# A change to a kernel

A Trainium2 kernel in raw Bass. Each change is traced through the code before it is run; then its result is given, and at the end why.

## The inputs

The reference program's inputs, by name, type and shape:

~~~text
L0_attn_inputs: float32 [1, 2048, 1024]
L0_attn_conv_w: float32 [3, 1024, 768]
L0_attn_conv_b: float32 [768]
L0_attn_wq: float32 [256, 16, 64]
L0_attn_bq: float32 [16, 64]
L0_attn_wk: float32 [256, 16, 64]
L0_attn_bk: float32 [16, 64]
L0_attn_wv: float32 [256, 16, 64]
L0_attn_bv: float32 [16, 64]
L0_attn_wo: float32 [16, 64, 256]
L0_attn_bo: float32 [256]
L0_attn_proj_w: float32 [256, 1024]
L0_attn_proj_b: float32 [1024]
L0_ffn_weight: float32 [1024, 1024]
L0_ffn_bias: float32 [1024]
L0_ffn_gate_w: float32 [8, 1024]
L0_ffn_in_channel_scale: float32 [8, 1024]
L0_ffn_out_channel_scale: float32 [8, 1024]
~~~

## The kernel

This version passes the check below. Parts that the changes do not touch are left out, as marked.

~~~python
from collections import namedtuple
from contextlib import ExitStack
import concourse.bass as bass
from concourse import mybir
F32 = mybir.dt.float32
F32R = mybir.dt.float32r
ALU = mybir.AluOpType
ACT = mybir.ActivationFunctionType
AX = mybir.AxisListType
P = 128
T = 2048
D = 1024
KD = D // P
E = 8
QROWS = 32
W = 256
WC = W // P
NCH = 3 * WC
TAPS = 3
H = 16
# ... lines 21 to 26 left out
HALF = 512
FTOK = 256
FT = FTOK // P
NG = T // FTOK
PIECES = [[], [0], [1], [2, 3]]
def wait(eng, sem, value):
    if not isinstance(value, int) or value > 0:
        eng.wait_ge(sem, value)
# ... lines 35 to 37 left out
def first_round(g):
    return isinstance(g, int) and g == 0
def early(g):
    return isinstance(g, int) and g < 2
def late(g):
# ... lines 43 to 49 stand in the diff
VectorSteps = namedtuple("VectorSteps", "start constants tile_stats mean_var stats normalise_tile normalise round_scales part_scales "
                                        "softmax scale low last_stats last_normalise differences body")
ScalarSteps = namedtuple("ScalarSteps", "copy_t sign_w copy_logits exponent copy_routing high copy_normed body")
TensorSteps = namedtuple("TensorSteps", "transposes logits logits_back routing in_scale normed body")
def feed_forward(nc, sems, set_up, turn, src, dst, w_t, bias, gate_t, ics, ocs, ident, X, conv, sb, banks):
# ... lines 55 to 63 stand in the diff
    l_full, l_copied, lt_full = sem("l_full"), sem("l_copied"), sem("lt_full")
# ... lines 65 to 71 left out
    y_stored = [sem(f"y_stored{p}") for p in range(2)]
# ... lines 73 to 79 left out
    wv = w_t.rearrange("(s k p) o -> s p k o", k=2, p=P)
# ... lines 81 to 88 left out
    ics3 = sb("ics3", [P, D], F32R)
    ocs3 = sb("ocs3", [P, D], F32R)
    hbias = sb("hbias", [P, D])
    gateT = sb("gateT", [P, (KD - 1) * E + QROWS])
    logT = sb("logT", [P, FTOK])
    four_to_one = sb("four_to_one", [P, E])
    rt4 = sb("rt4", [P, FT, P])
    rT = sb("rT", [P, 2, FTOK], F32R)
# ... lines 97 to 112 left out
        scale_rows = sb("ics_raw", [P, D])[:], sb("ocs_raw", [P, D])[:]
        rounded = sb("ics_hi", [P, D], F32R), sb("ocs_hi", [P, D], F32R)
# ... lines 115 to 177 left out
    def pool(pool):
# ... lines 179 to 199 left out
        def differences(g):
            quads = bass.ds(g * (FTOK // 4) + 1, FTOK // 4)
# ... lines 202 to 229 left out
    def vector(dve):
# ... lines 231 to 311 left out
        def low(g, p, k):
# ... lines 313 to 355 left out
        def differences(copied, first, count):
            quads = slice(first + 1, first + 1 + count)
# ... lines 358 to 399 left out
    def scalar(act):
        def copy_t(g, p, q):
            act.wait_ge(t_full, 4 * g + q + 1)
            wait(act, scaled, 8 * g - 16 + 2 * q + 2)
            bank = p_n if early(g) and q % 2 else p_t
            act.copy(xT[p][:, 2 * q:2 * q + 2, :], bank[:].rearrange("p (k t) -> p k t", k=2)).then_inc(t_copied, 1)
        def copy_logits(g):
            act.wait_ge(l_full, g + 1)
            act.copy(logT[:], p_r[:, 0:FTOK]).then_inc(l_copied, 1)
# ... lines 409 to 411 left out
        def copy_routing(g, p):
            act.wait_ge(r_full, g + 1)
            act.copy(rT[:, p, :], p_r[:, 0:FTOK]).then_inc(r_copied, 1)
        def high(g, p, k):
            act.wait_ge(scaled, 8 * g + k + 1)
# ... lines 417 to 423 stand in the diff
            k0 = c % 2 * 4
            bank = p_t if late(g) and c % 2 else p_n
            quads = bass.ds(g * (FTOK // 4) + (c // 2 * 32 + 1), 32)
            act.copy(Xp[:, k0:k0 + 4, :, quads], bank[:].rearrange("p (k s m) -> p k s m", k=4, s=4)).then_inc(n_copied, 1)
        def body(g, p):
            for q in range(4):
                act.wait_ge(o_full, 4 * g + q + 1)
                wait(act, m_scaled, 4 * g + q - 1)
# ... lines 432 to 570 left out
def first_phase(nc, sems, set_up, x, x1, w_t, bias, gate_t, ics, ocs, ident, X, conv):
    with ExitStack() as ctx:
        def sb(name, shape, dt=F32):
            if name == "w_raw":
                return nc.alloc_sbuf_tensor_at("f1_w_raw", shape, dt, offset=conv.at)
            return ctx.enter_context(nc.sbuf_tensor(f"f1_{name}", shape, dt))
        def ps(name, shape):
            return ctx.enter_context(nc.psum_tensor(f"f1_{name}", shape, F32))
        banks = tuple(ps(name, [P, HALF]) for name in ("p_t", "p_n", "p_r", "p_o")) + (ps("p_s", [P, 2, HALF]), ps("p_m", [P, 2, HALF]))
        first = feed_forward(nc, sems, set_up, 0, x, x1, w_t, bias, gate_t, ics, ocs, ident, X, conv, sb, banks)
# ... lines 581 to 683 left out
QUADS4 = T // 4
ROW = QUADS4 + 2
# ... lines 686 to 698 stand in the diff
            size = 4
            for n in shape[1:]:
                size *= n
            if offset is None:
                offset = self.end
                self.end += -(-size // 32) * 32
            return nc.alloc_sbuf_tensor_at(f"c_{name}", shape, dt, offset=offset)
        self.at = self.end = at
        self.vh = sb("vh", [P, 2, KD, QUADS4], F32R)
        self.vf = sb("vf", [P, 2, KD, QUADS4], F32, self.end)
# ... lines 709 to 737 stand in the diff
        j, c, h = n // (2 * NCH), n // 2 % NCH, n % 2
# ... lines 739 to 743 left out
        sp.dma_start(self.raw[:, h, taps, :], self.conv_w[c, h, :, taps, :]).then_inc(self.raw_loaded[h], 16)
# ... lines 745 to 755 left out
    def first_filter(self, dve, n, f):
        i, h = 2 * n + f, n % 2
        dve.wait_ge(self.outer_made, n + 1)
        if i >= RING:
# ... lines 760 to 766 stand in the diff
    shifted, plane_step = sem("shifted"), sem("plane_step")
# ... lines 768 to 774 stand in the diff
    vh, vf, vl, ring_f, ring, room, raw, Y = conv.vh, conv.vf, conv.vl, conv.ring_f, conv.ring, conv.room, conv.raw, conv.Y
    cb, ncb, used = conv.cb, conv.ncb, conv.used
    with ExitStack() as ctx:
        p_m = ctx.enter_context(nc.psum_tensor("c_p_m", [P, 2, 2, QUADS4], F32))
        p_u = ctx.enter_context(nc.psum_tensor("c_p_u", [P, 4, QUADS4], F32))
# ... lines 780 to 782 left out
        def plane(k, s, first=1):
# ... lines 784 to 787 left out
        def _(sp):
            sp.dma_start(cb[:], conv_b).then_inc(bias_loaded, 16)
            for n in range(2, PAIRS):
                conv.load(sp, n)
                if n == 4 * NCH + 3:
# ... lines 793 to 809 stand in the diff
                wait(pool, plane_step, 7 * k - 5)
                pool.tensor_tensor(room[:, 0], plane(k, 3, 0), plane(k, 1, 0), ALU.add).then_inc(shifted, 1)
                wait(pool, plane_step, 7 * k - 3)
                pool.tensor_tensor(room[:, 1], plane(k, 0, 2), plane(k, 0), ALU.subtract).then_inc(shifted, 1)
# ... lines 814 to 821 left out
        def _(act):
            def high(n, f):
                i, h = 2 * n + f, n % 2
                if n < 4 * NCH:
                    act.wait_ge(sum_made, i - 4 * NCH + 1)
                    source = p_u[:, 2 * h + f, :]
                else:
                    act.wait_ge(raw_loaded[h], 16 * (n // 2) + 16)
                    source = raw[:, h, 2 * f, :]
# ... lines 831 to 893 left out
            for n in range(4 * NCH + 2, PAIRS):
                for f in range(2):
                    high(n, f)
                if n % 2 and n >= 4 * NCH + 5:
# ... lines 898 to 903 stand in the diff
                w, r = plane(k, 3), plane(k, 2)
                dve.scalar_tensor_tensor(vf[:, 0, k, :], r, 2.0, w, ALU.mult, ALU.add).then_inc(data_ready, 1)
                dve.scalar_tensor_tensor(vf[:, 1, k, :], r, -2.0, w, ALU.mult, ALU.add).then_inc(data_ready, 1)
            def planes(k):
                done = 7 * k
                p0, p1, r, w = (plane(k, s) for s in range(4))
                dve.wait_ge(shifted, 2 * k + 2)
                wait(dve, plane_step, done)
                dve.scalar_tensor_tensor(p_u[:, 0, :], p1, -3.0, w, ALU.mult, ALU.add).then_inc(plane_step, 1)
                dve.scalar_tensor_tensor(p_u[:, 1, :], room[:, 0], 4.0, w, ALU.mult, ALU.add).then_inc(plane_step, 1)
                dve.scalar_tensor_tensor(p0, p0, -3.0, r, ALU.mult, ALU.add).then_inc(plane_step, 1)
                dve.scalar_tensor_tensor(r, r, -5.0, room[:, 1], ALU.mult, ALU.add).then_inc(plane_step, 1)
                dve.wait_ge(plane_step, done + 2)
                dve.scalar_tensor_tensor(p1, p1, -4.0, p_u[:, 1, :], ALU.mult, ALU.add).then_inc(plane_step, 1)
                dve.wait_ge(plane_step, done + 3)
                dve.tensor_tensor(w, p_u[:, 0, :], p0, ALU.subtract).then_inc(plane_step, 1)
                dve.tensor_tensor(p0, p_u[:, 0, :], p0, ALU.add).then_inc(plane_step, 1)
# ... lines 921 to 929 left out
            def finish(n, f):
# ... lines 931 to 933 left out
                else:
                    dve.wait_ge(filter_high, i - 4 * NCH + 1)
                    source = p_u[:, 2 * h + f, :] if n < 4 * NCH else raw[:, h, 2 * f, :]
# ... lines 937 to 1000 left out
            for n in range(4 * NCH, PAIRS):
# ... lines 1002 to 1011 left out
                if n % 2 and n >= 4 * NCH + 5:
                    m = (n - 4 * NCH - 5) // 2
# ... lines 1014 to 1019 stand in the diff
            conv.first_split_low(dve, NCH - 1)
        @block.tensor
        def _(pe):
            def bank_taken(n, f):
                if n < 2:
                    return
                if f == 0:
                    pe.wait_ge(first_taken, n - 1)
                elif n - 2 < NCH:
                    pe.wait_ge(second_taken, n - 1)
                elif n - 2 < 2 * NCH:
                    pe.wait_ge(first_taken, n - 1)
                else:
                    pe.wait_ge(y_final, n - 2 - 2 * NCH + 1)
            def product(n, h, f, q):
                j, c = n // NCH, n % NCH
                i, k = 4 * n + 2 * h + f, KQ * h + q
                slot, cols = i % RING, slice(q * P, q * P + P)
# ... lines 1038 to 1062 left out
GT = 4
GTOK = GT * P
AG = T // GTOK
QUADS = H // 4
# ... lines 1067 to 1071 left out
def general(first, last):
# ... lines 1073 to 1075 left out
    if not first:
        for n, u in enumerate((1, 3, 5, 7, 9, 11, 12, 13)):
            rounds[u].append(("proj", -1, n))
    after = [("wo", 0, m) for m in range(WC)]
# ... lines 1080 to 1091 stand in the diff
def number(g, first, last, step):
# ... lines 1093 to 1107 stand in the diff
    s_full, s_masked, s_max, s_bias, exp_done = sem("s_full"), sem("s_masked"), sem("s_max"), sem("s_bias"), sem("exp_done")
# ... lines 1109 to 1111 left out
    oo_hi, oo_lo = sem("oo_hi"), sem("oo_lo")
    x_loaded, x_biased, x_summed, x_stored = ([sem(f"{n}{t}") for t in range(GT)] for n in ("x_loaded", "x_biased", "x_summed", "x_stored"))
    x1v = x1.rearrange("(g t p) d -> g t p d", p=P, t=GT)
    x2v = x2.rearrange("(g t p) d -> g t p d", p=P, t=GT)
    with ExitStack() as ctx:
        def sb(name, shape, offset, dt=F32):
            return nc.alloc_sbuf_tensor_at(f"a_{name}", shape, dt, offset=conv.at + offset)
        def ps(name, shape):
            return ctx.enter_context(nc.psum_tensor(f"a_{name}", shape, F32))
        hi, lo = {}, {}
        for n, name in enumerate(WEIGHTS):
# ... lines 1123 to 1135 stand in the diff
        sums = sb("sums", [P, SLOTS, 4], 94272)
        start_cells = sb("start_cells", [P, 2], 94336)
        wp_raw = sb("wp_raw", [P, WC, D], 96256)
        lo["wp"] = sb("wp_lo", [P, WC, D], 96256, F32R)
        hi["wp"] = sb("wp_hi", [P, WC, D], 104448, F32R)
# ... lines 1141 to 1148 left out
        def second_sb(name, shape, dt=F32):
# ... lines 1150 to 1153 left out
            else:
# ... lines 1155 to 1157 left out
                small_at[0] += -(-size // 32) * 32
# ... lines 1159 to 1167 stand in the diff
        def parts(tensors):
            (lh, ll), (rh, rl) = tensors
            return ((lh, rh), (lh, rl), (ll, rh))
        def groups(eng, body):
            body(0, True, False)
            with eng.Fori(1, AG - 1) as g:
                body(g, False, False)
            body(AG - 1, False, True)
# ... lines 1176 to 1184 stand in the diff
                    sp.wait_ge(x_stored[n], 16 * before + 1)
                sp.dma_start(room, x1v[g, t]).then_inc(x_loaded[n], 16)
            def store_x(g, t):
                n, room, before = place(g, t)
                sp.wait_ge(x_summed[n], 2 * before + 2)
# ... lines 1190 to 1201 stand in the diff
                    for n in range(2):
                        sp.wait_ge(x_stored[n], 2 * 16 + 1)
                    s2.load_x(0, 0)
# ... lines 1205 to 1213 stand in the diff
                    store_x(g - 1, 0)
                    load_x(g - 1, 2)
# ... lines 1216 to 1229 stand in the diff
                s2.load_w(n)
            load_x(AG - 1, 0)
            load_x(AG - 1, 1)
            sp.wait_ge(pv_done, UNITS * AG)
# ... lines 1234 to 1236 left out
            sp.wait_ge(gen_full, number(AG - 1, False, True, ("wo", 0, WC - 1)) + 1)
# ... lines 1238 to 1250 left out
        def _(pool):
            s2 = second.pool(pool)
            pool.wait_ge(conv.first_taken, NCH)
            for a in range(4):
                rows = slice(32 * a, 32 * a + 32)
                wait(pool, mask_made, 3 * a)
                pool.memset(order[:], 0.0).then_inc(mask_made, 1)
                pool.wait_ge(mask_made, 3 * a + 1)
                pool.affine_select(out=order[:].rearrange("p (s m) -> p s m", s=4), in_=order[:].rearrange("p (s m) -> p s m", s=4),
                                   compare_op=ALU.is_ge, fill=MASKED, base=-(P - 1) * a,
                                   pattern=[[-1, 4], [-4, P // 4]], channel_multiplier=4).then_inc(mask_made, 1)
# ... lines 1262 to 1275 stand in the diff
                    add_bias(g - 1, 1)
                for u in range(UNITS):
                    pool.wait_ge(sum_inverted, UNITS * g + u + 1)
                    r = u % SLOTS
                    pool.tensor_tensor(s[:, r], s[:, r], sums[:, r].unsqueeze(2).broadcast_to([P, 4, P]),
# ... lines 1281 to 1286 stand in the diff
                    if last and u == 8:
                        s2.power(1)
                if last:
                    pool.wait_ge(s_full, UNITS * AG)
                    s2.zero_routing()
            groups(pool, body)
            for t in range(GT):
                add_bias(AG - 1, t)
            s2.power(2)
            s2.halve_bias()
            group_loop(pool, s2.body)
# ... lines 1298 to 1306 stand in the diff
                if what == "qk" and i % 2 == 0:
                    act.wait_ge(gen_full, count)
                    wait(act, s_full, UNITS * (g + offset) + 4 * (i // 4) - 4)
                    c = i // 2
                    act.activation(q[:, c // 2 % 2, c % 2, :], p, ACT.Identity, bias=bqs[:, c:c + 1]).then_inc(q_ready, 1)
                if what == "v":
                    act.wait_ge(gen_full, count)
                    wait(act, pv_done, UNITS * (g + offset))
                    act.copy(v[:, i // 2, i % 2 * HALF:i % 2 * HALF + HALF], p).then_inc(v_ready, 1)
                if what == "wo":
                    act.wait_ge(gen_full, count)
                    act.activation(oo[0][:, i, :], p, ACT.Identity, bias=bos[:, i:i + 1]).then_inc(oo_hi, 1)
            for c in range(NCH):
                conv.first_split_high(act, c)
# ... lines 1321 to 1329 stand in the diff
                for u in range(ROUNDS):
                    if u in TAKES_FIRST:
                        for step in rounds[u]:
                            n = number(g, first, last, step)
# ... lines 1334 to 1341 left out
                    if u not in TAKES_FIRST:
# ... lines 1343 to 1354 stand in the diff
                        s2.sign_w(0)
                        s2.sign_w(1)
                    if u >= V_LAG + 3 and (u - V_LAG - 3) % 4 == 0:
                        quad = (u - V_LAG - 3) // 4
                        act.wait_ge(pv_done, UNITS * g + 4 * quad + 4)
                        if not first:
                            act.wait_ge(gen_full, number(g, first, last, rounds[0][0]))
# ... lines 1362 to 1390 left out
        @block.vector
        def _(dve):
            s2 = second.vector(dve)
            for n in range(2):
# ... lines 1395 to 1404 stand in the diff
                if what == "qk" and i % 2 == 1:
                    dve.wait_ge(gen_full, count)
                    wait(dve, s_full, UNITS * (g + offset) + 4 * (i // 4) - 4)
                    c = i // 2
                    dve.tensor_scalar(kk[:, c // 2 % 2, c % 2, :], p, bks[:, c:c + 1], None, ALU.add).then_inc(k_ready, 1)
                if what == "wo":
                    dve.wait_ge(oo_hi, WC * (g + offset) + i + 1)
                    dve.scalar_tensor_tensor(oo[1][:, i, :], p, bos[:, i:i + 1], oo[0][:, i, :].bitcast(F32),
                                             ALU.add, ALU.subtract).then_inc(oo_lo, 1)
                if what == "proj":
                    n, room, before = place(g + offset, i // 2)
                    dve.wait_ge(gen_full, count)
                    dve.wait_ge(x_biased[n], before + 1)
                    cols = room[:, i % 2 * HALF:i % 2 * HALF + HALF]
                    dve.tensor_tensor(cols, p, cols, ALU.add).then_inc(x_summed[n], 1)
# ... lines 1420 to 1425 stand in the diff
                rounds, after = general(first, last)
                for u in range(ROUNDS):
                    if u < UNITS:
                        n, r = UNITS * g + u, u % SLOTS
                        dve.wait_ge(s_full, n + 1)
                        wait(dve, pt_full, n - SLOTS + 1)
# ... lines 1432 to 1434 left out
                        dve.tensor_reduce(sums[:, r], s[:, r], AX.X, ALU.max).then_inc(s_max, 1)
# ... lines 1436 to 1441 left out
                    for step in rounds[u]:
                        n = number(g, first, last, step)
                        take(g, n + 1, flat(first, last).index(step) % 2, step)
                    if T_LAG <= u < UNITS + T_LAG:
                        n, w = UNITS * g + u - T_LAG, u - T_LAG
# ... lines 1447 to 1455 stand in the diff
                                s2.tile_stats(h, h, (u - 6 * h) // 2)
# ... lines 1457 to 1464 left out
                    if u >= V_LAG + 3 and (u - V_LAG - 3) % 4 == 0:
                        quad = (u - V_LAG - 3) // 4
                        for i in range(2):
                            c = 2 * quad + i
                            dve.wait_ge(o_hi, KH * g + c + 1)
                            dve.scalar_tensor_tensor(oT[1][:, c, :], p_o[:, i, :], bvs[:, c:c + 1], oT[0][:, c, :].bitcast(F32),
                                                     ALU.add, ALU.subtract).then_inc(o_lo, 1)
                if first:
                    dve.wait_ge(wp_hi, 1)
                    dve.tensor_tensor(lo["wp"][:], wp_raw[:], hi["wp"][:].bitcast(F32), ALU.subtract).then_inc(wp_lo, 1)
# ... lines 1475 to 1493 left out
        def _(pe):
            s2 = second.tensor(pe)
            def bank_taken(g, step):
                what, offset, i = step
                g = g + offset
                if what == "qk":
                    wait(pe, k_ready if i % 2 else q_ready, 2 * QUADS * g + i // 2 + 1)
                if what == "v":
                    wait(pe, v_ready, 2 * GT * g + i + 1)
                if what == "wo":
                    wait(pe, oo_lo, WC * g + i + 1)
# ... lines 1505 to 1521 stand in the diff
                if what == "proj":
                    pe.wait_ge(oo_lo, WC * g + WC)
                    tokens, cols = slice(i // 2 * P, i // 2 * P + P), slice(i % 2 * HALF, i % 2 * HALF + HALF)
                    pairs = [(a[:, c, tokens], b[:, c, cols]) for c in range(WC) for a, b in parts((oo, (hi["wp"], lo["wp"])))]
                for n, (a, b) in enumerate(pairs):
                    if what == "wo" and n % 3 == 0:
                        pe.wait_ge(o_lo, KH * g + n // 3 + 1)
                    mm = pe.matmul(p_g[:, bank, :], a, b, start=n == 0, stop=n == len(pairs) - 1)
                mm.then_inc(gen_full, 1)
# ... lines 1531 to 1537 stand in the diff
                    product(g, n % 2, step)
                for u in range(ROUNDS):
                    if u < UNITS and u % 2 == 0:
                        quad, t0 = u // GT, u % GT
                        if t0 == 0:
                            pe.wait_ge(q_ready, 2 * QUADS * g + 2 * quad + 2)
                            pe.wait_ge(k_ready, 2 * QUADS * g + 2 * quad + 2)
                        wait(pe, s_masked, UNITS * g + u)
                        for b in range(4):
                            c, tokens = b // 2, slice((t0 + b % 2) * P, (t0 + b % 2) * P + P)
# ... lines 1548 to 1598 left out
            pe.wait_ge(conv.y_final, NCH)
            groups(pe, body)
            pe.wait_ge(wp_lo, 1)
            two_before = [("wo", 0, m) for m in range(WC)] + AFTER
# ... lines 1603 to 1610 left out
            for step in AFTER[-2:]:
                bank_taken(AG - 1, step)
            group_loop(pe, s2.body)
# ... lines 1614 to 1620 stand in the diff
        set_up = [sems.enter_context(nc.semaphore(f"f_{name}")) for name in SET_UP]
        with nc.Block() as block:
            @block.gpsimd
            def _(pool):
                pool.memset(ident[:], 0.0).then_inc(zeroed, 1)
                pool.wait_ge(zeroed, 1)
                pool.affine_select(out=ident[:], in_=ident[:], compare_op=ALU.not_equal, fill=1.0, base=0,
                                   pattern=[[-1, P]], channel_multiplier=1)
# ... lines 1629 to 1641 stand in the diff
    from concourse import mybir as _mybir
# ... lines 1643 to 1670 left out
~~~

## The check

Each version is built for the chip and then run in the instruction-level simulator with its race detector on. The run must end, and the outputs must be finite and agree with the reference within bounds. A version can fail by a data race, a semaphore race, a deadlock, NaN or inf, wrong values, a read of memory that it has not written, or a refusal by the build. The simulator fills memory that was never written with NaN and refuses most reads of bytes that still belong to an earlier tile. The race detector takes semaphore waits and drains, with what follows from them, as order. Queue order serves between TensorE's matmuls and transposes, except in the row-tile case below; on another engine it does not order a compute instruction's write after an earlier compute instruction's read, whatever the distance. It also counts as data races, when nothing orders them, two engines on one PSUM bank and 32-partition quadrant, reads included; two matmuls from different row tiles of one tiling mode into one bank and quadrant; and two Pool instructions in which different Q7 cores both read or both write the same 16 partitions, the cores being counted from each operand's start partition. A wait on an engine's compute instruction covers its earlier compute instructions. Most reads of SBUF or PSUM bytes last written under another tensor's name are refused, padding included.

## Change 1, to the kernel above

~~~diff
--- before.py
+++ after.py
@@ -43,7 +43,8 @@
     return isinstance(g, int) and g == NG - 1
 def exists(g):
     return not isinstance(g, int) or 0 <= g < NG
-SET_UP = ("first_loaded", "gate_loaded", "bias_loaded", "scales_loaded", "rows_zeroed", "adder_scales", "bias_halved", "w_signed")
+SET_UP = ("first_loaded", "gate_loaded", "bias_loaded", "scales_loaded", "rows_zeroed", "adder_scales", "bias_halved", "w_signed",
+          "w_loaded0", "w_loaded1", "w_loaded2", "w_loaded3")
 Phase = namedtuple("Phase", "sync pool vector scalar tensor")
 SyncSteps = namedtuple("SyncSteps", "load_x load_tiles load_gate load_scales load_w load_bias load_res store stored body")
 PoolSteps = namedtuple("PoolSteps", "zero_gate zero_scales set_half zero_routing power halve_bias body")
@@ -55,9 +56,9 @@
     tag = f"f{turn + 1}"
     def sem(name):
         return sems.enter_context(nc.semaphore(f"{tag}_{name}"))
-    first_loaded, gate_loaded, bias_loaded, scales_loaded, rows_zeroed, adder_scales, bias_halved, w_signed = set_up
+    first_loaded, gate_loaded, bias_loaded, scales_loaded, rows_zeroed, adder_scales, bias_halved, w_signed = set_up[:8]
+    w_loaded = set_up[8:]
     x_loaded = [sem(f"x_loaded{p}") for p in range(2)]
-    w_loaded = [sem(f"w_loaded{s}") for s in range(4)]
     consts = sem("consts")
     ln_stats, ln_mean, ln_var, ln_rstd, x_normed = (sem(n) for n in ("ln_stats", "ln_mean", "ln_var", "ln_rstd", "x_normed"))
     t_full, t_copied = sem("t_full"), sem("t_copied")
@@ -417,7 +418,7 @@
             wait(act, m_full, 4 * g - 4)
             act.copy(a_hi[p][:, k, :], scale_bank(g, k)[:, FTOK:HALF]).then_inc(hi_done, 1)
         def sign_w(k):
-            act.wait_ge(w_loaded[k // 2], 16)
+            act.wait_ge(w_loaded[k // 2], 16 + 16 * turn)
             act.activation(wsign[:, k, :], w_raw[:, k, :], ACT.Sign).then_inc(w_signed, 1)
         def copy_normed(g, c):
             act.wait_ge(n_full, 4 * g + c + 2)
@@ -686,13 +687,17 @@
 KQ = KD // 2
 STAGES = 3
 RING = 3
+XS_AT = (0, 32768, 16384)
+LATER = (T - 512) // 16
 PAIRS = STAGES * NCH * 2
 ENTRIES = 2 * PAIRS
 UNITS_C = STAGES * NCH
+def by_position(tokens):
+    return tokens.rearrange("p (t s m) -> p t s m", s=4, m=P // 4)
 def by_tile(planes):
     return planes.rearrange("p s (t m) -> p t s m", t=GT)
 class Convolution:
-    def __init__(self, nc, sems, at, conv_w):
+    def __init__(self, nc, sems, at, conv_w, out):
         def sem(name):
             return sems.enter_context(nc.semaphore(f"c_{name}"))
         def sb(name, shape, dt=F32, offset=None):
@@ -709,29 +714,80 @@
         self.vl = sb("vl", [P, 2, KD, QUADS4], F32R)
         self.ring_f = sb("ring_f", [P, RING, 2, KQ * P], F32, self.end)
         self.ring = sb("ring", [P, RING, 2, KQ * P], F32R)
+        self.room_at = self.end
         self.room = sb("room", [P, 3, QUADS4])
         self.raw = sb("raw", [P, 2, TAPS, KQ * P])
+        self.Y_at = self.end
         self.Y = sb("Y", [P, NCH, 4, QUADS4])
         self.cb, self.ncb = sb("cb", [P, NCH]), sb("ncb", [P, NCH])
-        self.conv_w = conv_w
+        self.conv_w, self.out = conv_w, out
         self.raw_loaded = [sem(f"raw_loaded{h}") for h in range(2)]
         self.outer_scaled, self.outer_made, self.sum_made = sem("outer_scaled"), sem("outer_made"), sem("sum_made")
         self.filter_high, self.filter_ready = sem("filter_high"), sem("filter_ready")
         self.chunk_used = sem("chunk_used")
-        self.first_taken, self.y_final, self.y_stored = sem("first_taken"), sem("y_final"), sem("y_stored")
-        self.xs = [sb("xs_hi", [P, NCH, GTOK], F32R, at), sb("xs_lo", [P, NCH, GTOK], F32R, at + 4 * 2 * KD * QUADS4)]
+        self.first_taken, self.y_final = sem("first_taken"), sem("y_final")
+        self.room_high = sb("room_high", [P, 4, QUADS4 - GTOK // 4], F32R, self.room_at)
+        self.Y_low = sb("Y_low", [P, NCH, 4, QUADS4], F32R, self.Y_at)
+        self.xs = [sb(f"xs{j}", [P, 2, WC, 4, GTOK // 4], F32R, at + XS_AT[j]) for j in range(3)]
         self.xs_hi, self.xs_lo = sem("xs_hi"), sem("xs_lo")
+        self.out_high, self.out_low = sem("out_high"), sem("out_low")
+        self.high_stored, self.low_stored = sem("high_stored"), sem("low_stored")
+    def planes(self, c, start, count):
+        planes = self.Y[:, c, :, start:start + count]
+        return planes if c < 2 * WC else planes.rearrange("p s (t m) -> p t s m", m=P // 4)
+    def first(self, c, part):
+        first = self.xs[c // WC][:, part, c % WC]
+        return first if c < 2 * WC else first.rearrange("p s m -> p (s m)").rearrange("p (t s m) -> p t s m", s=4, m=P // 4)
     def first_split_high(self, act, c):
-        act.wait_ge(self.chunk_used, 16 * (UNITS_C - 1) + c // KQ * 8 + c % KQ + 1)
+        act.wait_ge(self.chunk_used, 16 * (UNITS_C - 1) + (8 if c >= 2 * WC else 4))
         act.wait_ge(self.first_taken, 2 * NCH + c + 1)
         act.wait_ge(self.y_final, c + 1)
-        tokens = by_tile(self.Y[:, c, :, 0:GTOK // 4])
-        act.copy(self.xs[0][:, c, :].rearrange("p (t s m) -> p t s m", t=GT, s=4), tokens).then_inc(self.xs_hi, 1)
+        act.copy(self.first(c, 0), self.planes(c, 0, GTOK // 4)).then_inc(self.xs_hi, 1)
     def first_split_low(self, dve, c):
-        high, low = (x[:, c, :].rearrange("p (t s m) -> p t s m", t=GT, s=4) for x in self.xs)
-        tokens = by_tile(self.Y[:, c, :, 0:GTOK // 4])
         dve.wait_ge(self.xs_hi, c + 1)
-        dve.tensor_tensor(low, tokens, high.bitcast(F32), ALU.subtract).then_inc(self.xs_lo, 1)
+        dve.tensor_tensor(self.first(c, 1), self.planes(c, 0, GTOK // 4), self.first(c, 0).bitcast(F32), ALU.subtract).then_inc(self.xs_lo, 1)
+    def out_split_high(self, act, c, n):
+        if n == 0:
+            wait(act, self.high_stored, self.high_stores(c))
+            wait(act, self.out_low, c)
+            act.wait_ge(self.first_taken, 2 * NCH + c + 1)
+            act.wait_ge(self.y_final, c + 1)
+        if c < 2 * WC:
+            source, to = self.Y[:, c, n, GTOK // 4:], self.room_high[:, n, :]
+        else:
+            source, to = self.planes(c, GTOK // 4 + LATER * n, LATER), by_position(self.room_high[:, n, :])
+        act.copy(to, source).then_inc(self.out_high, 1)
+    def out_split_low(self, dve, c):
+        dve.wait_ge(self.out_high, 4 * c + 4)
+        if c < 2 * WC:
+            dve.tensor_tensor(self.Y_low[:, c, :, GTOK // 4:], self.Y[:, c, :, GTOK // 4:], self.room_high[:].bitcast(F32),
+                              ALU.subtract).then_inc(self.out_low, 1)
+        else:
+            place = c - 2 * WC
+            dve.wait_ge(self.low_stored, 48 * (place + 1))
+            for n in range(4):
+                last = dve.tensor_tensor(by_position(self.Y_low[:, place, n, GTOK // 4:]), self.planes(c, GTOK // 4 + LATER * n, LATER),
+                                         by_position(self.room_high[:, n, :]).bitcast(F32), ALU.subtract)
+            last.then_inc(self.out_low, 1)
+    def high_stores(self, c):
+        return 48 * min(c, 2 * WC) + 16 * max(c - 2 * WC, 0)
+    low_stores = high_stores
+    def store_high(self, sp, c):
+        sp.wait_ge(self.out_high, 4 * c + 4)
+        if c < 2 * WC:
+            for g in range(AG - 1):
+                quads = slice(g * GTOK // 4, (g + 1) * GTOK // 4)
+                sp.dma_start(self.out[0][c // WC, g, :, 0, c % WC], self.room_high[:, :, quads].bitcast(F32)).then_inc(self.high_stored, 16)
+        else:
+            sp.dma_start(self.out[1][:, 0, c % WC], self.room_high[:].bitcast(F32)).then_inc(self.high_stored, 16)
+    def store_low(self, sp, c):
+        sp.wait_ge(self.out_low, c + 1)
+        if c < 2 * WC:
+            for g in range(AG - 1):
+                quads = slice((g + 1) * GTOK // 4, (g + 2) * GTOK // 4)
+                sp.dma_start(self.out[0][c // WC, g, :, 1, c % WC], self.Y_low[:, c, :, quads].bitcast(F32)).then_inc(self.low_stored, 16)
+        else:
+            sp.dma_start(self.out[1][:, 1, c % WC], self.Y_low[:, c - 2 * WC, :, GTOK // 4:].bitcast(F32)).then_inc(self.low_stored, 16)
     def used(self, i):
         return 8 * (i // 2 + 1) if i < 4 else 4 * (i + 1)
     def load(self, sp, n):
@@ -760,7 +816,7 @@
             dve.wait_ge(self.chunk_used, self.used(i - RING))
         dve.scalar_tensor_tensor(self.ring_f[:, i % RING, 0, :], self.raw[:, h, 1, :], -2.0 if f else 2.0, self.raw[:, h, 0, :],
                                  ALU.mult, ALU.add).then_inc(self.filter_ready, 1)
-def conv_phase(nc, block, sems, conv, conv_b, Yd, X, attention_weights, x_room):
+def conv_phase(nc, block, sems, conv, conv_b, X, attention_weights, x_room, mask_made):
     def sem(name):
         return sems.enter_context(nc.semaphore(f"c_{name}"))
     bias_loaded, bias_negated = sem("bias_loaded"), sem("bias_negated")
@@ -768,7 +824,7 @@
     data_hi, data_ready = sem("data_hi"), sem("data_ready")
     second_taken = sem("second_taken")
     y_scaled, y_added = sem("y_scaled"), sem("y_added")
-    first_taken, y_final, y_stored = conv.first_taken, conv.y_final, conv.y_stored
+    first_taken, y_final = conv.first_taken, conv.y_final
     w_loaded, w_hi, w_lo = sem("w_loaded"), sem("w_hi"), sem("w_lo")
     raw_loaded, outer_made, sum_made = conv.raw_loaded, conv.outer_made, conv.sum_made
     filter_high, filter_ready, chunk_used = conv.filter_high, conv.filter_ready, conv.chunk_used
@@ -793,17 +849,14 @@
                     for m, w in enumerate(attention_weights):
                         sp.wait_ge(data_ready, 32 + (6, 8, 14, 16)[m])
                         sp.dma_start(w_parts[m][0], w).then_inc(w_loaded, 16)
-                c = (n - 4 * NCH - 4) // 2
-                if n >= 4 * NCH + 4 and n % 2 == 0:
-                    sp.wait_ge(y_final, c + 1)
-                    sp.wait_ge(first_taken, 2 * NCH + c + 1)
-                    sp.wait_ge(y_added, 5 * c + 5)
-                    sp.dma_start(Yd[c], Y[:, c].rearrange("p s m -> p (s m)")).then_inc(y_stored, 16)
-            for c in range(NCH - 2, NCH):
-                sp.wait_ge(y_final, c + 1)
-                sp.wait_ge(first_taken, 2 * NCH + c + 1)
-                sp.wait_ge(y_added, 5 * c + 5)
-                sp.dma_start(Yd[c], Y[:, c].rearrange("p s m -> p (s m)")).then_inc(y_stored, 16)
+                c = (n - 4 * NCH - 6) // 2
+                if n >= 4 * NCH + 6 and n % 2 == 0:
+                    conv.store_high(sp, c)
+                if n >= 4 * NCH + 6 and n % 2:
+                    conv.store_low(sp, c)
+            for c in range(NCH - 3, NCH - 1):
+                conv.store_high(sp, c)
+                conv.store_low(sp, c)
         @block.gpsimd
         def _(pool):
             def shift(k):
@@ -898,6 +951,12 @@
                     m = (n - 4 * NCH - 5) // 2
                     act.wait_ge(w_loaded, 16 * len(w_parts))
                     act.copy(w_parts[m][1], w_parts[m][0]).then_inc(w_hi, 1)
+                    if m == 0:
+                        act.wait_ge(mask_made, 12)
+                    for s in range(4):
+                        conv.out_split_high(act, m, s)
+            for s in range(4):
+                conv.out_split_high(act, NCH - 2, s)
         @block.vector
         def _(dve):
             def first_data(k):
@@ -1014,6 +1073,8 @@
                     dve.wait_ge(w_hi, m + 1)
                     whole, high, low = w_parts[m]
                     dve.tensor_tensor(low, whole, high.bitcast(F32), ALU.subtract).then_inc(w_lo, 1)
+                    conv.out_split_low(dve, m)
+            conv.out_split_low(dve, NCH - 2)
             for c in range(NCH - 1):
                 conv.first_split_low(dve, c)
             add(UNITS_C - 1)
@@ -1080,12 +1141,11 @@
     if not last:
         for n, part in enumerate((0, 2, 1, 3)):
             rounds[14 + n].append(("qk", 1, part))
-        after = [("v", 1, n) for n in range(2 * GT)] + after
+        after = after + [("v", 1, n) for n in range(2 * GT)]
     return rounds, after
 BEFORE = [("qk", 0, part) for part in range(4)] + [("v", 0, n) for n in range(2 * GT)]
 AFTER = [("proj", 0, n) for n in range(2 * GT)]
 TAKES_FIRST = (0, 2, 4, 6, 8, 10, 14, 15)
-SPLIT_ROUNDS = (11, 12, 13, 14, 15, 16)
 def flat(first, last):
     rounds, after = general(first, last)
     return sum(rounds, []) + after
@@ -1093,15 +1153,16 @@
     start = len(BEFORE) if first else len(BEFORE) + len(flat(True, False)) + len(flat(False, False)) * (g - 1)
     return start + flat(first, last).index(step)
 SECOND_AT = dict(wsign=0, w_raw=0, xin=4 * 4 * ROW * 4, y=6 * 4 * ROW * 4)
-SECOND_FROM_CONV = dict(xT0=0, ics_hi=12288, rt4=16384, ocs_hi=20480, rT=24576, logT=26624, xT1=32768, ocs3=61440, ocs_raw=61440, a_hi0=65536, ics3=73728, ics_raw=73728,
+SECOND_FROM_CONV = dict(xT0=0, ics_hi=8192, rt4=12288, ocs3=16384, ocs_raw=16384, ics3=20480, ics_raw=20480, ocs_hi=24576, rT=28672,
+                        logT=30720, xT1=32768, a_hi0=65536,
                         a_lo0=77824, res=112640, oscale=120832, hbias=124928, a_hi1=129024, a_lo1=137216)
 SECOND_SMALL = 94368
-def attention_phase(nc, block, sems, conv, Yd, x1, x2, x_room, x_at, wp, bq, bk, bv, bo, bp, ident, second_phase):
+def attention_phase(nc, block, sems, conv, mask_made, x1, x2, x_room, x_at, wp, bq, bk, bv, bo, bp, ident, second_phase):
     def sem(name):
         return sems.enter_context(nc.semaphore(f"a_{name}"))
-    proj_loaded, bias_loaded, mask_made = sem("proj_loaded"), sem("bias_loaded"), sem("mask_made")
+    proj_loaded, bias_loaded = sem("proj_loaded"), sem("bias_loaded")
     wp_hi, wp_lo = sem("wp_hi"), sem("wp_lo")
-    y_loaded = [sem(f"y_loaded{s}") for s in range(2)]
+    xs_loaded = [sem(f"xs_loaded{j}") for j in range(3)]
     xs_hi, xs_lo = conv.xs_hi, conv.xs_lo
     gen_full = sem("gen_full")
     q_ready, k_ready, v_ready = sem("q_ready"), sem("k_ready"), sem("v_ready")
@@ -1123,13 +1184,12 @@
             for part, w in enumerate((hi, lo)):
                 w[name] = x_room[:, 2 * n + part, 0:WC * HE].rearrange("p (c n) -> p c n", c=KH if name == "wo" else WC)
         xs = conv.xs
-        oo = [x[:, 2 * WC:NCH, :] for x in xs]
-        q = sb("q", [P, 2, 2, GTOK], 12288)
-        kk = sb("kk", [P, 2, 2, GTOK], 20480)
-        bps = sb("bps", [P, D], 28672)
+        oo = [sb("oo_hi", [P, WC, GTOK], 61440, F32R), sb("oo_lo", [P, WC, GTOK], 73728, F32R)]
+        q = sb("q", [P, 2, 2, GTOK], 8192)
+        kk = sb("kk", [P, 2, 2, GTOK], 24576)
+        bps = sb("bps", [P, D], 40960)
         v = sb("v", [P, GT, HE], 45056)
         s = sb("s", [P, SLOTS, 4, P], 65536)
-        yc = sb("yc", [P, 2, 4, GTOK // 4], 73728)
         pt = sb("pt", [P, SLOTS, 4, P], 77824)
         residual = sb("residual", [P, 2, D], 86016)
         nmx = sb("nmx", [P, SLOTS, 4], 94208)
@@ -1159,9 +1219,10 @@
                 assert small_at[0] <= conv.at + 96256
             return nc.alloc_sbuf_tensor_at(f"f2_{name}", shape, dt, offset=offset)
         second = second_phase(second_sb, (p_s[:, 0, :], p_s[:, 1, :], p_t[:, 0, :], p_t[:, 1, :], p_o, p_g))
-        Yp = Yd.rearrange("c p (s m) -> c p s m", s=4)
-        def tokens(c):
-            return by_tile(yc[:, c % 2])
+        def moving(j, part, c):
+            return by_tile(xs[j][:, part, c])
+        def stationary(part, c, t):
+            return xs[2][:, part, c].rearrange("p s m -> p (s m)")[:, t * P:(t + 1) * P]
         def place(g, t):
             n, before = (t, 0 if t >= 2 else 2 * g) if isinstance(g, int) and g == AG - 1 else (t % 2, 2 * g + t // 2)
             return n, residual[:, n, :] if n < 2 else v[:, n, :], before
@@ -1176,9 +1237,6 @@
         @block.sync
         def _(sp):
             s2 = second.sync(sp)
-            def load_y(g, c):
-                sp.wait_ge(xs_lo, NCH * g + c - 1)
-                sp.dma_start(yc[:, c % 2], Yp[c, :, :, bass.ds(g * (GTOK // 4), GTOK // 4)]).then_inc(y_loaded[c % 2], 16)
             def load_x(g, t):
                 n, room, before = place(g, t)
                 if n < 2:
@@ -1190,12 +1248,13 @@
                 sp.dma_start(x2v[g, t], room).then_inc(x_stored[n], 16)
             for to, of in ((bqs, bq), (bks, bk), (bvs, bv), (bos, bo)):
                 sp.dma_start(to[:], of).then_inc(bias_loaded, 16)
-            sp.wait_ge(conv.y_stored, 16)
+            sp.wait_ge(conv.low_stored, 48)
             sp.wait_ge(xs_lo, 1)
             sp.dma_start(wp_raw[:], wp).then_inc(proj_loaded, 16)
             sp.wait_ge(conv.chunk_used, 16 * UNITS_C)
             sp.dma_start(bps[:], bp.partition_broadcast(P)).then_inc(proj_loaded, 16)
-            sp.wait_ge(conv.y_stored, 16 * NCH)
+            conv.store_high(sp, NCH - 1)
+            conv.store_low(sp, NCH - 1)
             def body(g, first, last):
                 if last:
                     sp.wait_ge(gen_full, number(g - 1, False, False, ("v", 1, 2 * GT - 1)) + 1)
@@ -1205,9 +1264,6 @@
                     s2.load_x(1, 1)
                     s2.load_gate()
                     s2.load_scales()
-                if not last:
-                    load_y(g + 1, 0)
-                    load_y(g + 1, 1)
                 if not first:
                     load_x(g - 1, 0)
                     load_x(g - 1, 1)
@@ -1216,14 +1272,8 @@
                     store_x(g - 1, 1)
                     load_x(g - 1, 3)
                     store_x(g - 1, 2)
-                if not last:
-                    load_y(g + 1, 2)
-                    load_y(g + 1, 3)
                 if not first:
                     store_x(g - 1, 3)
-                if not last:
-                    load_y(g + 1, 4)
-                    load_y(g + 1, 5)
             groups(sp, body)
             sp.wait_ge(gen_full, number(AG - 1, False, True, ("qk", 0, 4 * QUADS - 1)) + 1)
             for n in range(KD // 2):
@@ -1262,14 +1312,26 @@
                 pool.wait_ge(mask_made, 3 * a + 2)
                 pool.tensor_copy(mask[rows, :], order[rows, :]).then_inc(mask_made, 1)
             pool.wait_ge(proj_loaded, 2 * 16)
+            values = conv.out[1].bitcast(F32R).rearrange("p a c s m -> p (a c) (s m)")
+            def load_xs(g, j):
+                if j < 2:
+                    pool.dma_start(xs[j][:], conv.out[0][j, g - 1].bitcast(F32R)).then_inc(xs_loaded[j], 16)
+                else:
+                    parts_of_group = values[:, :, bass.ds((g - 1) * GTOK, GTOK)]
+                    pool.dma_start(xs[2][:].rearrange("p a c s m -> p (a c) (s m)"), parts_of_group).then_inc(xs_loaded[j], 16)
+            pool.wait_ge(conv.high_stored, conv.high_stores(NCH))
+            pool.wait_ge(conv.low_stored, conv.low_stores(NCH))
             def add_bias(g, t):
                 n, room, before = place(g, t)
                 pool.wait_ge(x_loaded[n], 16 * before + 16)
                 pool.tensor_tensor(room, room, bps[:], ALU.add).then_inc(x_biased[n], 1)
             def body(g, first, last):
+                if not last:
+                    pool.wait_ge(v_ready, 2 * GT * g + 2 * GT)
+                    load_xs(g + 1, 2)
                 if last:
                     s2.zero_gate()
-                    pool.wait_ge(xs_lo, NCH * AG)
+                    pool.wait_ge(v_ready, 2 * GT * g + 2 * GT)
                     s2.zero_scales()
                 if not first:
                     add_bias(g - 1, 0)
@@ -1281,6 +1343,9 @@
                                        ALU.mult).then_inc(probs_ready, 1)
                     if not first and u in (5, 9):
                         add_bias(g - 1, (5, 9).index(u) + 2)
+                    if not last and u in (11, 12):
+                        pool.wait_ge(gen_full, number(g, first, last, ("qk", 0, 4 * QUADS - 13 + u)) + 1)
+                        load_xs(g + 1, u - 11)
                     if last and u == 3:
                         s2.set_half()
                         s2.power(0)
@@ -1298,9 +1363,6 @@
         @block.scalar
         def _(act):
             s2 = second.scalar(act)
-            def split_high(g, c):
-                act.wait_ge(y_loaded[c % 2], 48 * g + 16 * (c // 2) - 32)
-                act.copy(xs[0][:, c, :].rearrange("p (t s m) -> p t s m", t=GT, s=4), tokens(c)).then_inc(xs_hi, 1)
             def take(g, count, bank, step):
                 what, offset, i = step
                 p = p_g[:, bank, :]
@@ -1321,9 +1383,11 @@
             act.wait_ge(bias_loaded, 4 * 16)
             for n, step in enumerate(BEFORE):
                 take(0, n + 1, n % 2, step)
+                if step[0] == "v" and step[2] < 4:
+                    conv.out_split_high(act, NCH - 1, step[2])
             act.wait_ge(proj_loaded, 2 * 16)
-            act.wait_ge(conv.y_stored, 16 * NCH)
-            act.wait_ge(proj_loaded, 2 * 16)
+            act.wait_ge(conv.low_stored, conv.high_stores(NCH))
+            act.wait_ge(xs_lo, NCH)
             act.copy(hi["wp"][:], wp_raw[:]).then_inc(wp_hi, 1)
             def body(g, first, last):
                 rounds, after = general(first, last)
@@ -1343,12 +1407,6 @@
                         for step in rounds[u]:
                             n = number(g, first, last, step)
                             take(g, n + 1, flat(first, last).index(step) % 2, step)
-                    for c in range(NCH):
-                        if not last and u == SPLIT_ROUNDS[c]:
-                            reader = ("qk", 0, 4 * QUADS - 2 + c // 2) if c < 2 * WC else ("proj", -1, 2 * GT - 1)
-                            if reader in flat(first, last):
-                                act.wait_ge(gen_full, number(g, first, last, reader) + 1)
-                            split_high(g + 1, c)
                     if last and u >= UNITS:
                         s2.copy_t(0, 0, u - UNITS)
                     if last and u == UNITS + 1:
@@ -1395,10 +1453,6 @@
                 dve.memset(start_cells[:, n:n + 1], 0.0).then_inc(x_stored[n], 1)
             s2.start()
             s2.constants()
-            def split_low(g, c):
-                dve.wait_ge(xs_hi, NCH * g + c + 1)
-                high, low = (x[:, c, :].rearrange("p (t s m) -> p t s m", t=GT, s=4) for x in xs)
-                dve.tensor_tensor(low, tokens(c), high.bitcast(F32), ALU.subtract).then_inc(xs_lo, 1)
             def take(g, count, bank, step):
                 what, offset, i = step
                 p = p_g[:, bank, :]
@@ -1420,6 +1474,7 @@
             dve.wait_ge(bias_loaded, 4 * 16)
             for n, step in enumerate(BEFORE):
                 take(0, n + 1, n % 2, step)
+            conv.out_split_low(dve, NCH - 1)
             dve.wait_ge(proj_loaded, 2 * 16)
             dve.wait_ge(mask_made, 12)
             def body(g, first, last):
@@ -1447,9 +1502,6 @@
                         dve.wait_ge(pt_full, n + 1)
                         wait(dve, pv_done, n - w % 2 - 2)
                         dve.tensor_copy(pt[:, w % SLOTS].rearrange("p h t -> p (h t)"), p_t[:, w % 2, :]).then_inc(pt_copied, 1)
-                    for c in range(NCH):
-                        if not last and u == SPLIT_ROUNDS[c] + 1:
-                            split_low(g + 1, c)
                     if last:
                         for h in range(2):
                             if u in (6 * h, 6 * h + 2):
@@ -1505,17 +1557,24 @@
                 if what == "proj":
                     n, _, before = place(g, i // 2)
                     wait(pe, x_summed[n], 2 * before + i % 2 + 1)
+            def activations_ready(g, j):
+                if isinstance(g, int) and g == 0:
+                    pe.wait_ge(xs_lo, WC * (j + 1))
+                else:
+                    pe.wait_ge(xs_loaded[j], 16 * g)
             def product(g, bank, step):
                 what, offset, i = step
                 g = g + offset
                 if what == "qk":
-                    pe.wait_ge(xs_lo, NCH * g + (i % 2 + 1) * WC)
-                    name, c0, out = ("wq", "wk")[i % 2], i % 2 * WC, slice(i // 2 * P, i // 2 * P + P)
-                    pairs = [(a[:, c, out], b[:, c0 + c, :]) for c in range(WC) for a, b in parts(((hi[name], lo[name]), xs))]
+                    activations_ready(g, i % 2)
+                    name, out = ("wq", "wk")[i % 2], slice(i // 2 * P, i // 2 * P + P)
+                    pairs = [(a[:, c, out], moving(i % 2, part, c)) for c in range(WC)
+                             for a, part in parts(((hi[name], lo[name]), (0, 1)))]
                 if what == "v":
-                    pe.wait_ge(xs_lo, NCH * g + NCH)
-                    tokens, cols = slice(i // 2 * P, i // 2 * P + P), slice(i % 2 * HALF, i % 2 * HALF + HALF)
-                    pairs = [(a[:, 2 * WC + c, tokens], b[:, c, cols]) for c in range(WC) for a, b in parts((xs, (hi["wv"], lo["wv"])))]
+                    activations_ready(g, 2)
+                    cols = slice(i % 2 * HALF, i % 2 * HALF + HALF)
+                    pairs = [(stationary(part, c, i // 2), b[:, c, cols]) for c in range(WC)
+                             for part, b in parts(((0, 1), (hi["wv"], lo["wv"])))]
                 if what == "wo":
                     out = slice(i * P, i * P + P)
                     pairs = [(a[:, c, out], b[:, c, :]) for c in range(KH) for a, b in parts(((hi["wo"], lo["wo"]), oT))]
@@ -1531,7 +1590,7 @@
             def body(g, first, last):
                 rounds, after = general(first, last)
                 steps = flat(first, last)
-                two_before = (BEFORE[-2:] if first else [("wo", -1, m) for m in range(WC)]) + steps
+                two_before = BEFORE[-2:] + steps
                 def general_product(step):
                     n = steps.index(step)
                     bank_taken(g, two_before[n])
@@ -1614,7 +1673,8 @@
 def macaron_kernel(nc, x, conv_w, conv_b, wq, bq, wk, bk, wv, bv, wo, bo, wp, bp, w_t, bias, gate_t, ics, ocs, out):
     x1 = nc.dram_tensor("x_after_ffn1", (T, D), F32).ap()
     x2 = nc.dram_tensor("x_after_attention", (T, D), F32).ap()
-    conv_out = nc.dram_tensor("conv_out", (NCH, P, T), F32).ap()
+    conv_out = (nc.dram_tensor("query_key_parts", (2, AG - 1, P, 2, WC, 4, GTOK // 4), F32).ap(),
+                nc.dram_tensor("value_parts", (P, 2, WC, 4, LATER * 4), F32).ap())
     with ExitStack() as sems, ExitStack() as ctx:
         ident = ctx.enter_context(nc.sbuf_tensor("ident", [P, P], F32))
         zeroed = sems.enter_context(nc.semaphore("zeroed"))
@@ -1629,13 +1689,14 @@
         x_at = nc.sbuf_base
         with nc.sbuf_tensor("X", [P, KD, 4 * ROW], F32) as X:
             x_room = nc.alloc_sbuf_tensor_at("x_room", [P, KD, 4 * ROW], F32R, offset=x_at)
-            conv = Convolution(nc, sems, nc.sbuf_base, conv_w)
+            conv = Convolution(nc, sems, nc.sbuf_base, conv_w, conv_out)
             first_phase(nc, sems, set_up, x, x1, w_t, bias, gate_t, ics, ocs, ident, X, conv)
             def second_phase(sb, banks):
                 return feed_forward(nc, sems, set_up, 1, x2, out, w_t, bias, gate_t, ics, ocs, ident, None, None, sb, banks)
+            mask_made = sems.enter_context(nc.semaphore("a_mask_made"))
             with nc.Block() as block:
-                conv_phase(nc, block, sems, conv, conv_b, conv_out, X, (wq, wk, wv, wo), x_room)
-                attention_phase(nc, block, sems, conv, conv_out, x1, x2, x_room, x_at, wp, bq, bk, bv, bo, bp, ident, second_phase)
+                conv_phase(nc, block, sems, conv, conv_b, X, (wq, wk, wv, wo), x_room, mask_made)
+                attention_phase(nc, block, sems, conv, mask_made, x1, x2, x_room, x_at, wp, bq, bk, bv, bo, bp, ident, second_phase)
 def kernel(**inputs):
     import numpy as _np
     import concourse.bacc as _bacc
~~~

### Trace

1. Hunks in order.
   - SET_UP gains `w_loaded0..3`; `sign_w` waits `16 + 16 * turn`.
   - `Convolution`: new names `room_high` (over `room`), `Y_low` (over `Y`), three `xs` buffers at 0, 32768 and 16384; semaphores `out_high`, `out_low`, `high_stored`, `low_stored`; split and store helpers.
   - Sync: the `Yd` stores become `store_high`/`store_low`. Scalar and vector gain `out_split_high`/`out_split_low`.
   - `general`: `v` steps move after `wo`. `SPLIT_ROUNDS` is removed and `SECOND_FROM_CONV` re-laid.
   - Attention: `oo`, `q`, `kk`, `bps` move and `yc` goes. The `wp_raw` load now waits `low_stored`.
   - Pool loads `xs` for groups 1..3 by DMA. Tensor uses `activations_ready`. Two DRAM tensors replace `conv_out`, and `mask_made` is created earlier.

2. `w_loaded` is shared by both turns: the first turn raises each entry to 16, the second to 32. `sign_w` waits 16, then 32. The printed counts match; the increment inside `load_w` is left out.

3. Layout from `conv.at`. `vh` takes 0..32768; `vf`/`vl` 32768..65536; `ring` 3·2·512·4 = 12288, to 77824; `room` 77824..83968; `raw` to 96256; `Y` 6·8192, to 145408. `room_high` is 4·384·4 = 6144 bytes, exactly `room`. `Y_low[:, 0]` is 96256..104448 and `Y_low[:, 1]` is 104448..112640. Each `xs` is 8192 bytes: 0..8192, 32768..40960, 16384..24576. `q` is 8192..16384, `kk` 24576..32768, `bps` 40960..45056, `v` 45056..61440, `oo_hi` 61440..65536, `oo_lo` 73728..77824. These attention buffers are disjoint.

4. Does `room_high` get overwritten while a store still reads it? For c=1, `out_split_high` waits `high_stored >= high_stores(1)` = 48 and `out_low >= 1`. `store_high(1)` cannot issue before `out_high >= 8`, so at that wait only chunk 0's three stores exist and 48 means all landed. For c=5 the value is 48·4 + 16 = 208, again the full total of the stores so far. Order holds. Before c=0, `mask_made >= 12` covers Pool's mask work.

5. Does `pt` (77824..86016) overwrite `room_high` during the last store? Pool waits `high_stored >= high_stores(NCH)` = 192 + 32 = 224 before its groups. `pt` follows transposes that need Pool's `probs_ready`. That chain closes it.

6. Low parts for c=0..3: `Y_low[:, c, :, 128:]` is written at the same elements that the instruction reads from `Y`, leaving quads 0..127 under the name `Y` for `first_split`. For c=4, `place = 0`: `dve.wait_ge(self.low_stored, 48 * (place + 1))` waits 48, and four instructions then write `Y_low[:, 0, n, 128:]`. For c=5 the wait is 96 and the target is `Y_low[:, 1]`. Thus place 0 is used twice: by chunk 0 and again by chunk 4. Its readers are three stores for chunk 0, then the single `store_low(4)`.

7. Who next writes 96256..104448? `wp_raw = sb("wp_raw", [P, WC, D], 96256)` is 2·1024·4 = 8192 bytes, precisely `Y_low[:, 0]`. Sync's order: for n=30..35, c=0,1,2 are stored; then `for c in range(NCH - 3, NCH - 1)` stores c=3 and c=4. `store_low(4)` waits `out_low >= 5` and starts a DMA reading `Y_low[:, 0, :, 128:]`. Next on Sync come the bias loads, then `sp.wait_ge(conv.low_stored, 48)`, `sp.wait_ge(xs_lo, 1)` and `sp.dma_start(wp_raw[:], wp)`.

8. Does any wait cover `store_low(4)` before that write? Its increment is the thirteenth on `low_stored`: 4·48 + 16 = 208. The wait asks 48, the value chunk 0 alone supplies, and DVE already needed 48 before writing chunk 4's low part. `xs_lo >= 1` comes from `first_split_low(0)`, which follows `out_split_low(4)` on DVE; that orders the DVE writes, not the DMA read. `store_low(4)` therefore may still be reading bytes 512..2047 of each 2048-byte plane when the `wp_raw` load writes them.

9. Could issue on one queue order them? The Trainium skill's page on DMA bandwidth and descriptors says that nothing orders DMAs across the 16 engines and that the completion semaphore is the ordering a kernel author has. The two DMAs sit on Sync with only the 48 wait between them. The detector takes waits and drains as order, and outside TensorE queue order does not put a write after an earlier read. Between this read and this write there is no edge.

10. Is the neighbouring place safe? `hi["wp"]` at 104448 covers `Y_low[:, 1]`, reused by chunk 5. Scalar waits `low_stored >= conv.high_stores(NCH)` = 224 and `xs_lo >= NCH` before that copy, so every low store is finished. The uncovered write is the `wp_raw` load alone.

11. Chunk 5's circle: Scalar splits it after v steps 0..3 of `BEFORE`, waiting `high_stored >= 208`, which Sync's c=4 store supplies. DVE's `out_split_low(5)` follows its `BEFORE` takes and waits `out_high >= 24`, which Scalar gives without DVE's later work. Sync's `store_high(5)` follows `chunk_used`. No cycle appears in the printed lines.

12. Reloads of `xs`: j=2 waits `v_ready >= 8g + 8`, after all v products of g. At u=11, `4 * QUADS - 13 + u` = 14, the last reader of `xs[0]`; at u=12 it is 15, the last of `xs[1]`. Tensor waits `xs_loaded[j] >= 16 * g`, one DMA per group with one in flight. The reloaded bytes carry the `xs` name, and both DRAM tensors are fully stored before the 224 waits release Pool.

13. `two_before`: with `v` last in `after`, the two preceding products of a middle group are v 6 and 7 of offset 0, which `BEFORE[-2:]` names. `oo` no longer shares `xs`, so `proj` readers no longer gate the loads.

14. Forecast: one fault stands. The 48 wait fitted a place 0 used once; with chunk 4 stored from the same bytes, the `wp_raw` load is unordered against that store's read on every schedule. Waits, not timing, define the order, so a data race is expected. Wrong value parts would be its numeric form, but the detector should report first.

Verdict before the run: it fails with a data race (chance of passing: 7 in 100).

### Result

The version passed the check.

## Why change 1 passed

A near version failed with a data race:

~~~text
RaceCondition: Single-core race (core 0)
WRITE(c_room_high_80) without proper synchronization with prior op READ(c_room_high_80) which is DVE instruction #689, but this WRITE is only synchronized with DVE instructions through #686.
Prior Instruction I-4271 : DVE TensorTensor wait:S[c_out_high]>=16 out=[dt.float32r@c_Y_low_81_set+6272:[[12288, 128], [512, 4], [1, 384]]] in=[dt.float32@c_Y_77_set+6272:[[12288, 128], [512, 4], [1, 384]], dt.float32@c_room_high_80_set:[[1536, 128], [1, 1536]]] op=AluOpType.subtract  update:S[c_out_low]++1
[cut]
~~~

From that version to this one:

~~~diff
--- before.py
+++ after.py
@@ -750,4 +750,5 @@
         if n == 0:
             wait(act, self.high_stored, self.high_stores(c))
+            wait(act, self.out_low, c)
             act.wait_ge(self.first_taken, 2 * NCH + c + 1)
             act.wait_ge(self.y_final, c + 1)
~~~

The easiest place to break is `room_high`, one 6144-byte buffer refilled for each chunk by Scalar. It has two readers: the high store and the subtract on Vector. `wait(act, self.high_stored, self.high_stores(c))` covers only the store. `wait(act, self.out_low, c)` covers the subtract.

The near version lacks exactly that second line. Its message names the read: a TensorTensor waiting `c_out_high>=16`, with output at 6272 = 3·2048 + 128, so chunk 3. The writer's line is cut; in print only the copies of `out_split_high` write under that name, so it is a Scalar copy, likely the first for chunk 4. That copy waits for 192 on `high_stored`, and the message says it knew Vector only through #686, while the read is #689. With the line, chunk 4 waits `out_low >= 4`, which that very subtract raises. For chunk 5, `last.then_inc(self.out_low, 1)` covers chunk 4's four subtracts. No circle forms: Vector's subtract needs only Scalar's earlier copies, and for chunks 4 and 5 low stores already issued.

The rule comes from the check and the message: a write after another engine's read needs a wait that covers the read.

The `wp_raw` load behind `store_low(4)` has no covering wait in print. The run reported nothing there; likely the detector takes a later packet's write as coming after an earlier packet's read within one ring, that is one queue of one DMA engine.

The trace in hindsight. Step 9 went wrong. "Between this read and this write there is no edge" carried the queue rule for engine instructions over to two DMAs issued from Sync, unchecked. The pass refutes it as a forecast. Its "only the 48 wait between them" also skips `sp.wait_ge(xs_lo, 1)`, which steps 7 and 8 list; that wait does not cover the store's read either. No semaphore in print closes the pair, so the recount of 48 against 208 stands; the passing version still has this pair with no wait between them that covers the read. The DMA page says that within one queue of one SDMA engine a later descriptor's completion implies earlier ones have finished reading, yet that nothing orders DMAs across the 16 engines, so the pass does not settle the chip.

Step 8's "the value chunk 0 alone supplies" is right as a count, 3·16, but on the chip reaching 48 need not mean that chunk 0's stores have landed. `store_low(1)` waits only on `out_low`, so its increments can help fill 48; the same page warns of DMAs in flight sharing a semaphore. Not run on a chip.

Step 4 asked only whether a store still reads `room_high`. It quoted `out_low >= 1` without naming the Vector subtract it protects, although `out_split_low` prints that read.

To carry over. When a staging buffer is refilled, list every reader, the store and the computing engine alike, and match each to its own wait. Do not forecast a checker's race between two DMAs of one issuing queue from a rule stated for engine instructions.
